# A change to a kernel

A Trainium2 kernel in raw Bass. Each change is traced through the code before it is run; then its result is given, and at the end why.

## The inputs

The reference program's inputs, by name, type and shape:

~~~text
x: float32 [32, 128, 128]
ctx_1024: float32 [32, 128, 128]
L0_attn_ddlerp_w: float32 [128, 128]
L0_attn_mix_r: float32 [128]
L0_attn_mix_k: float32 [128]
L0_attn_mix_v: float32 [128]
L0_attn_mix_g: float32 [128]
L0_attn_mix_w: float32 [128]
L0_attn_r_w: float32 [128, 128]
L0_attn_k_w: float32 [128, 128]
L0_attn_v_w: float32 [128, 128]
L0_attn_g_w: float32 [128, 128]
L0_attn_w_w: float32 [128, 128]
L0_attn_out_w: float32 [128, 128]
L0_attn_gn_weight: float32 [128]
L0_attn_gn_bias: float32 [128]
L0_xattn_wq_w: float32 [128, 1024]
L0_xattn_wq_b: float32 [1024]
L0_xattn_wk_w: float32 [128, 1024]
L0_xattn_wk_b: float32 [1024]
L0_xattn_wv_w: float32 [128, 1024]
L0_xattn_wv_b: float32 [1024]
L0_xattn_mk: float32 [1, 128, 1024]
L0_xattn_mv: float32 [1, 128, 1024]
L0_xattn_wo_w: float32 [1024, 128]
L0_xattn_wo_b: float32 [128]
L0_ffn_router_w: float32 [8, 128]
L0_ffn_w1: float32 [8, 512, 128]
L0_ffn_b1: float32 [8, 512]
L0_ffn_w2: float32 [8, 128, 512]
L0_ffn_b2: float32 [8, 128]
L1_attn_mask: int32 [2, 256]
L1_attn_Wq: float32 [128, 128]
L1_attn_Wk: float32 [128, 128]
L1_attn_Wv: float32 [128, 128]
L1_attn_gq: float32 [8]
L1_attn_bq: float32 [8]
L1_attn_gk: float32 [8]
L1_attn_bk: float32 [8]
L1_attn_Wo: float32 [128, 128]
L1_attn_bo: float32 [128]
L1_xattn_W_proj: float32 [128, 128]
L1_xattn_b_proj: float32 [128]
L1_ffn_weight: float32 [128, 128]
L1_ffn_bias: float32 [128]
L1_ffn_delta_w: float32 [128, 4]
L1_ffn_delta_act: float32 [1]
~~~

## The kernel

This version passes the check below. Parts that the changes do not touch are left out, as marked.

~~~python
from contextlib import ExitStack
import concourse.bass as bass
from concourse import mybir
F32 = mybir.dt.float32
F32R = mybir.dt.float32r
BF16 = mybir.dt.bfloat16
U32 = mybir.dt.uint32
I32 = mybir.dt.int32
ALU = mybir.AluOpType
ACT = mybir.ActivationFunctionType
AX = mybir.AxisListType
D = 128
T = 128
SEQS = 32
GS = 4
GROUPS = SEQS // GS
N = GS * T
H = 16
DH = D // H
# ... lines 20 to 22 left out
E = 8
# ... lines 24 to 35 left out
def bcast(ap, axis, n):
    shape = list(ap.shape)
    shape.insert(axis, n)
    return ap.unsqueeze(axis).to_broadcast(shape)
CAP = SEQS * T + T
TILES = 2 * SEQS * T // T + E - 1
# ... lines 42 to 52 left out
for _g in range(GROUPS - 2):
    BLOCKS += [("local", _g), ("self", _g + 2)]
BLOCKS += [("local", GROUPS - 2), ("local", GROUPS - 1)]
SELF_AT = [8 * BLOCKS.index(("self", _g)) for _g in range(GROUPS)]
LOCAL_AT = [8 * BLOCKS.index(("local", _g)) for _g in range(GROUPS)]
# ... lines 58 to 83 stand in the diff
SECOND_GATHER = (44, 52, 60, 68)
FRONT = {**{f"sum{b}": at for b, at in enumerate((40, 41, 43, 45))}, "stat0": 44, "stat1": 46, "pow": 48, "nm": 48, "xn0": 48,
         "xn1": 49, "bias": 53,
         "square": 54, "reduce": 56, "guess": 57, "inv0": 57, "inv1": 58, "inv2": 59, "kn": 60, "qn": 61}
SECOND_SUMS = {0: 49, 1: 57, 2: 65, 3: TILES + 1}
SECOND_STATS = {58: [0, 1], 66: [2], TILES + 1: [3]}
FRONT_TURNED = {51: ("dx", 0), 52: ("qk", 0), 53: ("qk", 1), 54: ("v", 0),
                **{62 + 2 * b: ("kt", b) for b in range(GS)}, **{63 + 2 * b: ("qt", b) for b in range(GS)}}
LOCAL = {"load": -10, "e_stat0": -8, "e_stat1": -4, "e_stat2": -2, "e_stat3": 0, "e_nm0": -7, "e_nm1": -3, "e_nm2": -1,
         "e_nm3": 1, "e0": -6, "e1": -2, "e2": 0, "e3": 4, "v0": -3, "v1": -1, "v2": 1, "v3": 3,
         **{f"ft_stat{b}": 10 + 2 * b for b in range(GS)}, "ft_eps0": 12, "ft_nm0": 13, "ft_eps1": 16, "ft_nm1": 17,
         "quant0": 18, "quant1": 20, "quant2": 21, "quant3": 23, "ft_bias": 19, "ft": 24, "fmm": 25, "sum": 25, "store": 26}
# ... lines 96 to 103 stand in the diff
    g, r = divmod(slot - offset, SLOTS)
    return g if r == 0 and 0 <= g < GROUPS else None
def self_at(slot, name):
    for g, start in enumerate(SELF_AT):
        offset = SELF[name]
        if g and slot == SELF_BY_SLOT.get(g, {}).get(name, None if offset is None else start + offset):
            return g
    return None
def local_at(slot, name):
    for g, start in enumerate(LOCAL_AT):
        if slot == start + (LOCAL_EDGE if g in (0, GROUPS - 2, GROUPS - 1) else LOCAL)[name]:
# ... lines 115 to 147 left out
SEMS = (
# ... lines 149 to 157 left out
    "m_tab", "m_zd", "in_m0", "in_m1", "in_m2", "in_m3", "in_m4", "in_m5",
    "st_m0", "st_m1", "st_m2", "st_m3",
    "m_xt", "m_xc", "m_w", "m_up", "m_ht", "m_dn", "m_y", "m_fr", "m_fr_read",
    "m_pad", "in_g",
# ... lines 162 to 168 stand in the diff
    "h_wo", "h_add",
)
def decoder(nc, d):
    ctx = ExitStack()
    with ctx:
        S = {n: ctx.enter_context(nc.semaphore(n)) for n in SEMS}
        P = ctx.enter_context(nc.psum_tensor("P", [128, 8, 512], F32))
        xs = nc.dram_tensor("scr_xs", (ROWS, D), F32, kind="Internal").ap()
        ys = nc.dram_tensor("scr_ys", (TILES * T, D), F32, kind="Internal").ap()
        xres = nc.dram_tensor("scr_x", (SEQS, T, D), F32, kind="Internal").ap()
        def sb(name, shape, dt=F32):
            return ctx.enter_context(nc.sbuf_tensor(name, shape, dt))
        ident = sb("ident", [128, 128])
        identb = sb("identb", [128, 128], BF16)
        maskb = sb("maskb", [128, 2, 128], BF16)
# ... lines 184 to 186 left out
        wD = sb("wD", [128, 3 * 128])
        wDo = sb("wDo", [128, 128])
        gbs = sb("gbs", [128, 8])
        wE = sb("wE", [128, 128])
# ... lines 191 to 311 left out
        def sb_shared(name, words):
            return shared.enter_context(nc.sbuf_tensor(name, [128, words], F32, side="right"))
# ... lines 314 to 329 left out
        def first_phase():
            own = ExitStack()
            def sb1(name, shape, dt=F32):
                return own.enter_context(nc.sbuf_tensor(name, shape, dt))
# ... lines 334 to 352 left out
            KT = kt_w2.rearrange("p (c n) -> p c n", n=N + MEM)
# ... lines 354 to 385 left out
            def filled(name, g):
                return b7[name, g] + 1
# ... lines 388 to 409 left out
            def unit(i):
                g, u = divmod(i, SLOTS)
                if g == GROUPS - 1 and u >= 8:
                    return g, 2 + u % 2, u // 2 - 4
                return g, u // 4, u % 4
# ... lines 415 to 433 left out
            def scores(i):
# ... lines 435 to 440 left out
            def sync_program(sp):
# ... lines 442 to 444 left out
                for s in range(FIRST, LAST):
# ... lines 446 to 521 left out
                    for half, after in ((0, UNITS - 8), (1, UNITS)):
                        if s == after:
                            sp.wait_ge(S["b_s"], after)
                            e0, e1 = half * E // 2, (half + 1) * E // 2
# ... lines 526 to 586 left out
            def tensor_program(pe):
# ... lines 588 to 598 left out
                def bank7_free(name, g):
                    if b7[name, g]:
                        pe.wait_ge(S["b7_read"], b7[name, g])
# ... lines 602 to 611 left out
                for s in range(FIRST, LAST):
# ... lines 613 to 618 left out
                    if 0 <= s < UNITS:
# ... lines 620 to 624 left out
                        for cc in range(2):
                            for hh in range(2):
                                part, c = slice(64 * hh, 64 * hh + 64), 2 * hq + cc
                                keys = KT[part, c, :].rearrange("p (m k) -> p m k", k=T)[:, b:GS + 1:GS - b, :]
                                m = nc.tensor.matmul(scores(s)[:, hh, cc * KEYS:(cc + 1) * KEYS], QT[part, c, b * T:(b + 1) * T],
                                                     keys, start=True, stop=True)
                        m.then_inc(S["b_s"], 1)
                    i = s - LAG_PT
                    if 0 <= i < UNITS:
# ... lines 634 to 640 left out
                        for kb in range(2):
                            for h in range(4):
                                k = 4 * kb + h
                                for half in range(2):
                                    part = slice(64 * half, 64 * half + 64)
# ... lines 646 to 734 left out
                    if chunk:
                        g, c, keys = chunk
# ... lines 737 to 749 left out
                    if chunk:
                        g, b, half = chunk
# ... lines 752 to 761 left out
                    if chunk:
                        g, b, half = chunk
# ... lines 764 to 791 left out
            def scalar_program(act):
                act.wait_ge(S["su_half"], 1)
                nc.scalar.activation(rs[:, 0, 0:GS], mhalf[:, :], ACT.Tanh)
                def got(name, g):
                    act.wait_ge(S["b7"], filled(name, g))
# ... lines 797 to 804 left out
                for s in range(FIRST, LAST):
# ... lines 806 to 903 left out
                    if chunk:
                        g, c, keys = chunk
# ... lines 906 to 940 left out
            def vector_program(dve):
# ... lines 942 to 968 left out
                for s in range(FIRST, LAST):
                    chunk = v_chunk(s - 1)
                    if chunk:
                        g, b, half = chunk
                        part = slice(half * 512, (half + 1) * 512)
# ... lines 974 to 979 left out
                    if chunk:
                        g, b, half = chunk
# ... lines 982 to 1097 left out
                    if g is not None:
                        home = xb[:, g % 3, :, :]
# ... lines 1100 to 1139 left out
                    if chain:
                        c, g, lo, hi = chain
                        gt, eq = g_gt[:, lo:hi, :, :], g_eq[:, lo:hi, :, :]
                        two, its, part = sel[:, lo:hi, :], lg[:, lo:hi, :], rank[:, lo:hi, :]
# ... lines 1144 to 1214 left out
        def homes_of_groups():
            def sb_home(name, shape):
                return ctx.enter_context(nc.sbuf_tensor(name, shape, F32))
# ... lines 1218 to 1221 left out
        def second_phase(homes):
            own = ExitStack()
            def sb2(name, shape, dt=F32):
                return own.enter_context(nc.sbuf_tensor(name, shape, dt))
            w1, w2, b1, b2 = r8_w1, kt_w2[:, 0:E * F], mixing[:, 0:E * D], mixing[:, 8 * N:8 * N + E * D]
            qS, kS, vD, xb, ya, yb, xnD, xTd, qkv, qkq, hn3 = homes
# ... lines 1228 to 1279 left out
            def pool_program(pool):
                def gather(g, k):
# ... lines 1282 to 1369 left out
                nc.tensor.transpose(P[0:3, 7, 0:128], vals[:, :], ident[:, :]).then_inc(S["m_turn"], 1)
# ... lines 1371 to 1388 left out
            def scalar_program(act):
# ... lines 1390 to 1415 left out
                e1, = table(mybir.EngineType.Activation, 1, 0, (E - 1) * D, 1)
                for t in range(TILES):
# ... lines 1418 to 1420 left out
                    for c in range(FC):
                        m = nc.scalar.activation(hT[:, t % 3, c, :], P[:, 2 + t % 2, c * 128:(c + 1) * 128], ACT.Gelu,
                                                 bias=b1[:, bass.ds(e1 + c, 1)])
                    m.then_inc(S["m_ht"], 1)
                    if t + 1 < TILES:
                        e1, = table(mybir.EngineType.Activation, 1, t + 1, (E - 1) * D, 1)
# ... lines 1427 to 1437 left out
            def vector_program(dve):
# ... lines 1439 to 1456 left out
                nc.vector.tensor_scalar(vals[:, 0:1], its_expert, float(F), None, ALU.mult).then_inc(S["m_vals"], 1)
                nc.vector.tensor_scalar(vals[:, 1:2], its_expert, float(D), None, ALU.mult).then_inc(S["m_vals"], 1)
# ... lines 1459 to 1493 left out
                        nc.vector.tensor_copy(slot_out[:, :, :], step).then_inc(S["m_out"], 1)
# ... lines 1495 to 1511 left out
                def front(t):
# ... lines 1513 to 1537 left out
                    for k, name, dst in ((1, "kn", kS), (0, "qn", qS[:, 0])):
                        if t == FRONT[name]:
                            dve.wait_ge(S["d_inv"], 1)
                            dve.wait_ge(S["m_pad"], 8)
                            nc.vector.tensor_tensor(dst[:, :, :, 0:DH], qkv[:, 0, :, k * 128:(k + 1) * 128]
                                                    .rearrange("p b (h c) -> p b h c", c=DH),
                                                    bcast(y3[:, :, k * H:(k + 1) * H], 3, DH), ALU.mult)\
                              .then_inc(S["d_qkn"], 1)
                def copied(t):
# ... lines 1547 to 1549 left out
                    nc.vector.tensor_copy(xT[:, t % 3, :], P[:, t % 2, 0:128]).then_inc(S["m_xc"], 1)
                e2 = {}
# ... lines 1552 to 1556 left out
                for t in range(TILES + 2):
                    k = t - 2
                    if k >= 0:
# ... lines 1560 to 1562 left out
                        nc.vector.tensor_tensor(yt[:, k % STORES, :], P[:, 6 + k % 2, 0:128], b2[:, bass.ds(e2.pop(k), D)],
                                                ALU.add).then_inc(S["m_y"], 1)
# ... lines 1565 to 1575 left out
        def third_phase(homes):
            own = ExitStack()
            def sb3(name, shape, dt=F32):
                return own.enter_context(nc.sbuf_tensor(name, shape, dt))
            qS, kS, vD, xb, ya, yb, xnD, xTd, qkv, qkq, hn = homes
# ... lines 1581 to 1587 left out
            mx = sb3("mx", [128, 2, H])
            mxT = sb3("mxT", [H, T])
            et = sb3("et", [128, 4, 2, 4, T])
            ot = sb3("ot", [128, 2, 2, T])
            on3 = sb3("on3", [128, 2, 128])
            oTh = sb3("oTh", [128, 2, 128])
            xf = sb3("xf", [128, GS, 128])
            xfT = sb3("xfT", [128, N])
            q3 = [sb3(f"q{k}", [128, GS, 128]) for k in range(3)]
# ... lines 1597 to 1624 stand in the diff
                return slice(GS * g, GS * g + GS)
            def home(g):
                return xb[:, g % HOMES, :, :]
            def home_loads(g):
                return 16 * (len(range(g % HOMES, TILES, LOADS)) + 1)
            def key_loads(g):
                return 16 * (4 * GS * (g // 2 + 1) + g % 2)
            def unit(u):
                kind, g = BLOCKS[u // 8]
                return kind == "local", g, (u % 8) // 2, u % 2
            def pass_of(u):
                return u // 2
# ... lines 1637 to 1644 left out
            def adds_until(s):
                return max(min(s - 8, UNITS_H) // 2, 0)
            def sync_program(sp):
                sp.wait_ge(S["m_y"], TILES)
                for k in range(STORES):
                    sp.wait_ge(S[f"st_m{k}"], 16 * len(range(k, TILES, STORES)))
# ... lines 1651 to 1655 left out
                for s in range(FIRST_H, LAST_H):
# ... lines 1657 to 1676 left out
                    if g is not None:
                        sp.wait_ge(S["h7_read"], filled("fmm", g))
# ... lines 1679 to 1682 left out
            def pool_program(pool):
                for s in range(FIRST_H, LAST_H):
# ... lines 1685 to 1713 left out
                    if g is not None:
                        pool.wait_ge(S["d_xn"], GS * g + GS)
                        nc.gpsimd.tensor_tensor(home(g), home(g), bcast(bias4[:, 1, :], 1, GS), ALU.add)\
                          .then_inc(S["d_xb"], 1)
                    for b in range(GS):
# ... lines 1719 to 1722 left out
                        if g is not None:
# ... lines 1724 to 1732 left out
                            nc.gpsimd.tensor_tensor(home(g)[:, b, :], home(g)[:, b, :], bias4[:, 2, :], ALU.add)\
                              .then_inc(S["e_xb"], 1)
# ... lines 1735 to 1743 left out
            def tensor_program(pe):
                def bank7_free(name, g):
                    if h7[name, g]:
                        pe.wait_ge(S["h7_read"], h7[name, g])
# ... lines 1748 to 1753 left out
                def operands(s, middle):
                    g = self_at(s, "dxt")
                    if g is not None and (("dxt", g) in MIDDLE) == middle:
                        bank7_free("dxt", g)
                        pe.wait_ge(S["d_xn"], GS * g + GS)
                        turn(bank7, xnD).then_inc(S["h7"], 1)
                    for b in range(GS):
                        g = self_at(s, f"kt{b}")
                        if g is not None and ((f"kt{b}", g) in MIDDLE) == middle:
                            bank7_free(f"kt{b}", g)
                            pe.wait_ge(S["d_qkn"], 2 * g + 1)
                            turn(bank7, quads(kS[:, b])).then_inc(S["h7"], 1)
                        g = self_at(s, f"qt{b}")
                        if g is not None and ((f"qt{b}", g) in MIDDLE) == middle:
                            bank7_free(f"qt{b}", g)
                            pe.wait_ge(S["d_qkn"], 2 * g + 2)
                            turn(bank7, quads(qS[:, g % 2, b])).then_inc(S["h7"], 1)
                    for b in range(GS):
                        g = local_at(s, f"e{b}")
                        if g is not None and ((f"e{b}", g) in MIDDLE) == middle:
# ... lines 1774 to 1782 stand in the diff
                for s in range(FIRST_H, LAST_H):
                    def score(u, a, k):
# ... lines 1785 to 1791 stand in the diff
                        keys = kTe[:, g % 2] if local else kTd[g % 2]
                        cols, part = slice(b * T, (b + 1) * T), slice(64 * r + 32 * k, 64 * r + 32 * k + 32)
                        return nc.tensor.matmul(scoresT[:, k, a, :], keys[part, a, cols], queries(local, g)[part, a, cols],
                                                start=True, stop=True)
# ... lines 1796 to 1807 stand in the diff
                            pe.wait_ge(S[f"in_kt{g % 2}"], key_loads(g))
                        elif g:
                            pe.wait_ge(S["h7_read"], max(filled(f"{name}{b}", g) for name in ("kt", "qt")))
                    if 0 <= u < UNITS_H:
                        pe.wait_ge(S["in_q"], 16 * (pass_of(u) + 1))
                        if u:
                            pe.wait_ge(S["h_exp"], u)
                    for a in range(4):
                        if 0 <= s < UNITS_H:
# ... lines 1817 to 1819 left out
                                m.then_inc(S["h_s"], 1)
                        if 0 <= u < UNITS_H:
                            score_turned(u, a, 0)
# ... lines 1823 to 1828 stand in the diff
                        local, g, b, r = unit(u)
                        pe.wait_ge(S["h_sel"], u + 1)
                        if u:
                            pe.wait_ge(S["h_ot"], u)
                        pe.wait_ge(S["h_q2"], min(s, UNITS_H) // 2)
                        if s >= 9:
                            pe.wait_ge(S["h_oth"], min(s - 7, UNITS_H) // 2)
                        if local:
                            pe.wait_ge(S["e_vm"], GS * g + b + 1)
                        elif g:
                            pe.wait_ge(S["h7_read"], filled("v", g))
                        v = vE if local else vD[:, g % 2]
                        for t in range(2):
                            for j in range(4):
                                m = nc.tensor.matmul(pv_bank[32 * j:32 * j + 32, t * T:(t + 1) * T],
# ... lines 1844 to 1869 stand in the diff
                        n = pass_of(u)
                        pe.wait_ge(S["h_on"], n + 1)
                        pe.wait_ge(S["h_ot"], min(s - 5, UNITS_H))
# ... lines 1873 to 1897 stand in the diff
                        pe.wait_ge(S["h7_read"], filled("dxt", g))
                        for b in range(GS):
                            m = nc.tensor.matmul(bank7[:, b * T:(b + 1) * T], xTd[:, b * T:(b + 1) * T], wD[:, 256:384],
                                                 start=True, stop=True)
                        m.then_inc(S["h7"], 1)
                    operands(s, False)
                    g = local_at(s, "ft")
                    if g is not None:
                        bank7_free("ft", g)
                        pe.wait_ge(S["f_xq"], g + 1)
                        turn(bank7, xf).then_inc(S["h7"], 1)
                    g = local_at(s, "fmm")
                    if g is not None:
                        bank7_free("fmm", g)
                        pe.wait_ge(S["h7_read"], filled("ft", g))
                        for b in range(GS):
# ... lines 1914 to 1921 stand in the diff
                def turned_rows(s, middle):
                    g = self_at(s, "dxt")
                    if g is not None and (("dxt", g) in MIDDLE) == middle:
                        got("dxt", g)
                        nc.scalar.copy(xTd[:, :], bank7).then_inc(S["h7_read"], 1)
                def operands(s, middle):
                    for b in range(GS):
                        g = self_at(s, f"kt{b}")
                        if g is not None and ((f"kt{b}", g) in MIDDLE) == middle:
                            got(f"kt{b}", g)
                            if g >= 2:
                                act.wait_ge(S["h_st"], SELF_AT[g - 2] + 2 * b + 2)
                            nc.scalar.activation(kTd[g % 2][:, :, b * T:(b + 1) * T],
                                                 bank7.rearrange("p (a n) -> p a n", a=4), ACT.Identity,
                                                 bias=gbs[:, 5:6], scale=gbs[:, 2:3]).then_inc(S["h7_read"], 1)
                        g = self_at(s, f"qt{b}")
                        if g is not None and ((f"qt{b}", g) in MIDDLE) == middle:
# ... lines 1939 to 1941 left out
                            nc.scalar.activation(qTd[g % 2][:, :, b * T:(b + 1) * T],
                                                 bank7.rearrange("p (a n) -> p a n", a=4), ACT.Identity,
                                                 bias=gbs[:, 1:2], scale=gbs[:, 0:1]).then_inc(S["h7_read"], 1)
                    for b in range(GS):
                        g = local_at(s, f"e{b}")
                        if g is not None and ((f"e{b}", g) in MIDDLE) == middle:
                            got(f"e{b}", g)
                            if g:
                                act.wait_ge(S["h_st"], LOCAL_AT[g - 1] + 2 * b + 2)
# ... lines 1951 to 1956 stand in the diff
                        for k in range(STORES):
                            act.wait_ge(S[f"st_m{k}"], 16 * len(range(k, TILES, STORES)))
                        nc.scalar.copy(kTe[:, 0, :, :].rearrange("p a n -> p (a n)"),
                                       mask4[:, 1:2].to_broadcast([128, 4 * N])).then_inc(S["m_pad"], 1)
                    n = s // 2 - 1
                    if s % 2 == 0 and 0 <= n < UNITS_H // 2:
                        local, g, b, r = unit(2 * n)
# ... lines 1964 to 1966 left out
                        nc.scalar.copy(mxT[:, :], mx_bank).then_inc(S["h_q2"], 1)
                        act.wait_ge(S["h_q2"], n + 1)
                        act.dma_start(queries(local, g)[DH:128:32, :, b * T:(b + 1) * T],
                                      mxT[:, :]).then_inc(S["in_q"], 16)
                    turned_rows(s, True)
                    u = s - 3
                    if 0 <= u < UNITS_H:
                        act.wait_ge(S["h_st"], u + 1)
# ... lines 1975 to 1980 stand in the diff
                        n = pass_of(u)
                        act.wait_ge(S["h_tr"], n + 1)
                        if n >= 2:
                            act.wait_ge(S["h_wo"], n - 1)
                        nc.scalar.copy(oTh[:, n % 2, :], oT_bank).then_inc(S["h_oth"], 1)
                    u = s - 5
                    if 0 <= u < UNITS_H:
                        act.wait_ge(S["h_pv"], u + 1)
                        if u >= 2:
# ... lines 1990 to 2010 stand in the diff
                        if g >= 2:
                            act.wait_ge(S["h_pv"], SELF_AT[g - 2] + 8)
                        else:
                            copied(act)
                        nc.scalar.copy(vD[:, g % 2, :, :, 0:DH], bank7.rearrange("p (b h c) -> p b h c", b=GS, c=DH))\
                          .then_inc(S["h7_read"], 1)
                    operands(s, False)
                    g = local_at(s, "ft")
                    if g is not None:
                        got("ft", g)
# ... lines 2021 to 2031 stand in the diff
                    if g is not None:
                        act.wait_ge(S["d_v"], g + 1)
                        nc.scalar.activation(hn[:, 1, :], hn[:, 0, :].bitcast(I32), ACT.Exp, bias=root[:, 0:1],
                                             scale=-0.5 * LN2 / 2.0 ** 23).then_inc(S["d_gs"], 1)
                    for b in range(GS):
                        g = local_at(s, f"e_nm{b}")
                        if g is not None:
                            act.wait_ge(S["e_nm"], GS * g + b + 1)
                            if g:
                                act.wait_ge(S["h7"], filled(f"e{b}", g - 1))
# ... lines 2042 to 2045 left out
                    for k in range(2):
                        g = self_at(s, f"xn{k}")
                        if g is not None:
                            act.wait_ge(S["d_nm"], g + 1)
                            if g >= 2:
                                act.wait_ge(S["h7"], filled("dxt", g - 1))
                            for b in (2 * k, 2 * k + 1):
                                ln_scale(act, 0, b, home(g)[:, b, :], xnD[:, b, :], "d_xn")
                    for k in range(2):
                        g = local_at(s, f"ft_nm{k}")
                        if g is not None:
                            act.wait_ge(S["f_nm"], 2 * g + k + 1)
                            if g:
                                act.wait_ge(S["h7"], filled("ft", g - 1))
                            for b in (2 * k, 2 * k + 1):
                                ln_scale(act, 2, b, home(g)[:, b, :], xf[:, b, :], "f_xn")
            def vector_program(dve):
# ... lines 2063 to 2066 left out
                for s in range(FIRST_H, LAST_H):
                    if 0 <= s < UNITS_H:
                        local, g, b, r = unit(s)
                        dve.wait_ge(S["h_s"], s + 1)
# ... lines 2071 to 2088 stand in the diff
                        dve.wait_ge(S["d_qkn"], 2 * g)
                        link(dve, nc.vector.tensor_reduce(v3, qkq[:, :, :].rearrange("p b (g c) -> p b g c", c=DH), AX.X, ALU.add))
                        nc.vector.tensor_scalar(v, v, 1.0 / DH, LN_EPS, ALU.mult, ALU.add).then_inc(S["d_v"], 1)
                    for k in range(2):
# ... lines 2093 to 2097 left out
                    for k, name in ((1, "kn"), (0, "qn")):
                        g = self_at(s, name)
                        if g is not None:
                            dve.wait_ge(S["d_inv"], g + 1)
                            if k:
                                dst = kS[:, :, :, 0:DH]
                                if g >= 2:
                                    dve.wait_ge(S["h7"], filled("kt3", g - 1))
                            else:
                                dst = qS[:, g % 2, :, :, 0:DH]
                                if g >= 2:
                                    if g > 2:
                                        dve.wait_ge(S["h7"], queries_turned("qt", g - 2))
# ... lines 2111 to 2114 left out
                            nc.vector.tensor_tensor(dst, qkv[:, g % 2, :, k * 128:(k + 1) * 128]
                                                    .rearrange("p b (h c) -> p b h c", c=DH),
                                                    bcast(y3[:, :, k * H:(k + 1) * H], 3, DH), ALU.mult)\
                              .then_inc(S["d_qkn"], 1)
# ... lines 2119 to 2130 left out
                    for b in range(GS):
                        g = self_at(s, f"sum{b}")
                        if g is not None:
# ... lines 2134 to 2137 left out
                            for k, (rows_of, gate) in enumerate(((ya, gate_a), (yb, gate_b))):
                                nc.vector.scalar_tensor_tensor(
                                    out=home(g)[:, b, :], in0=rows_of[:, b, :], scalar=gate[:, at:at + 1],
                                    in1=home(g)[:, b, :], op0=ALU.mult, op1=ALU.add).then_inc(S["d_cmb"], 1)
# ... lines 2142 to 2155 left out
                            if k == 3:
                                m.then_inc(S["f_xq"], 1)
                    g = local_at(s, "sum")
                    if g is not None:
# ... lines 2160 to 2179 stand in the diff
        homes = homes_of_groups()
        second = second_phase(homes)
        shared.close()
        third = third_phase(homes)
# ... lines 2184 to 2253 left out
~~~

## The check

Each version is built for the chip and then run in the instruction-level simulator with its race detector on. The run must end, and the outputs must be finite and agree with the reference within bounds. A version can fail by a data race, a semaphore race, a deadlock, NaN or inf, wrong values, a read of memory that it has not written, or a refusal by the build. The simulator fills memory that was never written with NaN and refuses most reads of bytes that still belong to an earlier tile.

## Change 1, to the kernel above

~~~diff
--- before.py
+++ after.py
@@ -58,26 +58,26 @@
 UNITS_H = 8 * len(BLOCKS)
 SELF = {"load": -44, **{f"gather{k}": 2 * k - 48 for k in range(2 * GS)},
         "sum0": -40, "sum1": -38, "sum2": -30, "sum3": -29, "stat0": -28, "stat1": -27, "nm": -26, "xn0": -26, "xn1": -26,
-        "dxt": -25, "bias": -25, "qk0": -24, "qk1": -23, "qk2": -22, "qk3": -21, "square": -21, "v": -19, "reduce": -20,
+        "dxt": -25, "bias": -25, "qk0": -23, "qk1": -21, "square": -21, "v": -19, "reduce": -20,
         "guess": -19, "inv0": -18, "inv1": -16, "kn": -14, "qn": -13,
-        "qp": None, "kt0": -13, "qt0": -12, "kt1": -11, "kt2": -7, "qt2": -6, "qt1": -5, "kt3": -2, "qt3": -1}
+        "kt0": -13, "qt0": -12, "kt1": -11, "kt2": -7, "qt2": -6, "qt1": -5, "kt3": -2, "qt3": -1}
 SELF_BY_SLOT = {
     1: {"load": None, **{f"gather{k}": None for k in range(2 * GS)},
         "sum0": None, "sum1": None, "sum2": None, "sum3": None, "stat0": None, "stat1": -2, "nm": -1, "xn0": -1, "xn1": -1,
-        "dxt": 1, "bias": 7, "qk0": None, "qk1": None, "qk2": None, "qk3": None, "qp": 2, "square": 2, "v": 3,
+        "dxt": 1, "bias": 7, "qk0": 2, "qk1": 2, "square": 2, "v": 3,
         "reduce": 3, "guess": 3, "inv0": 4, "inv1": 4, "kn": 5, "qn": 6,
         "kt0": 6, "qt0": 7, "kt1": 7, "qt1": 8, "kt2": 9, "qt2": 10, "kt3": 11, "qt3": 12},
     2: {**{f"gather{k}": k // 2 for k in range(2 * GS)},
         "sum0": 2, "sum1": 2, "sum2": 6, "sum3": 7, "stat0": 8, "stat1": 8, "nm": 9, "xn0": 9, "xn1": 10,
-        "dxt": 11, "bias": 11, "qk0": 12, "qk1": 13, "qk2": 14, "qk3": 15, "square": 15, "v": 13, "reduce": 16,
+        "dxt": 11, "bias": 11, "qk0": 13, "qk1": 15, "square": 15, "v": 17, "reduce": 16,
         "guess": 17, "inv0": 18, "inv1": 19, "kn": 20, "qn": 21,
         "kt0": 21, "qt0": 22, "kt1": 23, "qt1": 24, "kt2": 25, "qt2": 26, "kt3": 27, "qt3": 28},
     3: {**{f"gather{k}": 9 + k for k in range(2 * GS)},
         "sum0": 12, "sum1": 14, "sum2": 19, "sum3": 20, "stat0": 14, "stat1": 20, "nm": 21, "xn0": 21, "xn1": 22,
-        "dxt": 23, "bias": 23, "qk0": 24, "qk1": 25, "qk2": 26, "qk3": 27, "square": 27, "v": 25, "reduce": 28, "guess": 29,
+        "dxt": 23, "bias": 23, "qk0": 25, "qk1": 27, "square": 27, "v": 29, "reduce": 28, "guess": 29,
         "inv0": 30, "inv1": 31, "kn": 34, "qn": 35,
         "kt0": 35, "qt0": 36, "kt1": 37, "qt1": 38, "kt2": 39, "kt3": 40, "qt2": 41, "qt3": 42},
-    4: {**{f"gather{k}": 17 + k for k in range(2 * GS)}, "sum0": 23, "sum1": 24, "stat0": 29},
+    4: {**{f"gather{k}": 17 + k for k in range(2 * GS)}, "sum0": 23, "sum1": 24, "stat0": 29, "qk0": 33, "qk1": 34},
     5: {"sum0": 35, "sum1": 40},
 }
 FIRST_GATHER = 37
@@ -96,8 +96,8 @@
 LOCAL_EDGE = {**LOCAL, **{f"{name}{b}": at + 2 * b for b in range(GS)
                           for name, at in (("e_stat", -6), ("e_nm", -5), ("v", -2))},
               "e0": -4, "e1": -2, "e2": 0, "e3": 2, "ft_eps0": 15, "ft_nm0": 16}
-BANK7_H = ("dxt", "qp", "v", "kt0", "qt0", "kt1", "qt1", "kt2", "qt2", "kt3", "qt3", "e0", "e1", "e2", "e3", "ft", "fmm")
-MIDDLE = (("qt0", 1), ("kt3", 1), ("qt3", 1), ("kt1", 2), ("kt2", 2), ("qt0", 3), ("kt1", 3), ("kt3", 3), ("qt2", 3),
+BANK7_H = ("dxt", "qk0", "qk1", "v", "kt0", "qt0", "kt1", "qt1", "kt2", "qt2", "kt3", "qt3", "e0", "e1", "e2", "e3", "ft", "fmm")
+MIDDLE = (("qk0", 1), ("kt3", 2), *[(_name, _g) for _name in ("kt2", "qt1") for _g in range(4, GROUPS - 1)], ("qt0", 1), ("kt3", 1), ("qt3", 1), ("kt1", 2), ("kt2", 2), ("qt0", 3), ("kt1", 3), ("kt3", 3), ("qt2", 3),
           ("qt3", 3), ("qt2", 2), ("e2", 7))
 FIRST_H, LAST_H = -2, UNITS_H + 21
 def group_at(slot, offset):
@@ -162,7 +162,7 @@
     "h7", "h7_read", "in_ctk0", "in_ctk1",
     "in_kt0", "in_kt1", "st_o0", "st_o1",
     "d_cmb", "d_mv", "d_ve", "d_rs", "d_nm", "d_xn", "d_xb", "d_sq", "d_v", "d_gs", "d_inv", "d_qkn", "su_g",
-    "m_vals", "m_turn", "m_xb", "m_out", "qk", "qk_read", "p_qp", "p_qp_read",
+    "m_vals", "m_turn", "m_xb", "m_out",
     "e_mv", "e_nm", "e_xn", "e_xb", "e_vm",
     "f_mv", "f_nm", "f_xn", "f_yb", "f_xq",
     "h_s", "h_max", "h_t", "h_q2", "in_q", "h_st", "h_exp", "h_sel", "h_pv", "h_ot", "h_back", "h_on", "h_tr", "h_oth",
@@ -1597,28 +1597,25 @@
             small = [sb3(f"qs{k}", [128, GS * NB]) for k in range(3)]
             ri3 = sb3("ri3", [128, 16])
             root = sb3("root", [128, 1])
-            h7, qk_use, qk_before = {}, {}, {}
+            h7 = {}
             for s in range(FIRST_H, LAST_H):
                 for middle in (True, False):
                     for name in BANK7_H:
                         g = (self_at if name in SELF else local_at)(s, name)
                         if g is not None and ((name, g) in MIDDLE) == middle:
                             h7[name, g] = len(h7)
-                qk_before[s] = len(qk_use)
-                for b in range(GS):
-                    g = self_at(s, f"qk{b}")
-                    if g:
-                        qk_use[b, g] = len(qk_use)
-                qk_before[s + 1] = len(qk_use)
             bank7 = P[:, 7, :]
-            scores = P[:, 0:2, :].rearrange("p k (m n) -> p k m n", m=4)
+            SCORE_BANKS = (0, 1, 6)
             scoresT = P[:, 2:4, :].rearrange("p k (m n) -> p k m n", m=4)
             pv_bank = P[:, 5, 0:2 * T]
             oT_bank = P[:, 5, 2 * T:3 * T]
             mx_bank = P[0:H, 5, 3 * T:4 * T]
             wo_bank = P[:, 4, 0:T]
-            qk_bank = P[:, 4, 2 * T:4 * T]
-            turned = P[:, 6, :]
+            turned = P[:, 4, T:T + H * (DH + 1)]
+            def score_bank(s, k):
+                return P[:, SCORE_BANKS[(2 * s + k) % 3], :]
+            def half(s, k):
+                return 2 * s + k + 1
             def filled(name, g):
                 return h7[name, g] + 1
             def rows(g):
@@ -1774,9 +1771,20 @@
                             bank7_free(f"e{b}", g)
                             pe.wait_ge(S["e_xn"], GS * g + b + 1)
                             turn(bank7, quads(xnE[:, b])).then_inc(S["h7"], 1)
+                def products(s, middle):
+                    for k in range(2):
+                        g = self_at(s, f"qk{k}")
+                        if g and ((f"qk{k}", g) in MIDDLE) == middle:
+                            bank7_free(f"qk{k}", g)
+                            pe.wait_ge(S["h7_read"], filled("dxt", g))
+                            for i in range(2):
+                                b = 2 * k + i
+                                m = nc.tensor.matmul(bank7[:, 256 * i:256 * i + 256], xTd[:, b * T:(b + 1) * T], wD[:, 0:256],
+                                                     start=True, stop=True)
+                            m.then_inc(S["h7"], 1)
                 def maxima(n):
                     if 0 <= n < UNITS_H // 2:
-                        pe.wait_ge(S["h_max"], 2 * n + 2)
+                        pe.wait_ge(S["h_max"], half(2 * n + 1, 1))
                         if n >= 2:
                             pe.wait_ge(S["h_ot"], 2 * n - 3)
                         nc.tensor.transpose(mx_bank, mx[:, n % 2, :], ident[:, :]).then_inc(S["h_t"], 1)
@@ -1785,7 +1793,7 @@
                         local, g, b, r = unit(u)
                         q, keys = queries(local, g), kTe[:, g % 2] if local else kTd[g % 2]
                         cols, part = slice(b * T, (b + 1) * T), slice(64 * r + 32 * k, 64 * r + 32 * k + 32)
-                        return nc.tensor.matmul(scores[:, k, a, :], q[part, a, cols], keys[part, a, cols], start=False,
+                        return nc.tensor.matmul(score_bank(u, k)[:, a * T:(a + 1) * T], q[part, a, cols], keys[part, a, cols], start=False,
                                                 stop=(a == 3))
                     def score_turned(u, a, k):
                         local, g, b, r = unit(u)
@@ -1796,12 +1804,14 @@
                     u = s - 3
                     if 0 <= s < UNITS_H:
                         local, g, b, r = unit(s)
-                        if s:
-                            pe.wait_ge(S["h_max"], s)
-                        else:
+                        if s == 0:
                             pe.wait_ge(S["m_fr_read"], len(FRONT_TURNED))
                         for k in range(2):
-                            nc.tensor.matmul(P[:, k, :], identb[:, :], bcast(maskb[:, local, :], 1, 4),
+                            if half(s, k) == 3:
+                                pe.wait_ge(S["m_y"], TILES)
+                            if half(s, k) > 3:
+                                pe.wait_ge(S["h_max"], half(s, k) - 3)
+                            nc.tensor.matmul(score_bank(s, k), identb[:, :], bcast(maskb[:, local, :], 1, 4),
                                              start=True, stop=False)
                         if local:
                             pe.wait_ge(S["h7_read"], filled(f"e{b}", g))
@@ -1823,6 +1833,9 @@
                             m = score_turned(u, a, 1)
                             if a == 3:
                                 m.then_inc(S["h_st"], 1)
+                        if a == 1 and s % 2 == 0:
+                            maxima(s // 2 - 1)
+                    products(s, True)
                     operands(s, True)
                     u = s - 5
                     if 0 <= u < UNITS_H:
@@ -1844,26 +1857,28 @@
                                                      v[:, b, head_at(r, t, j), :], et[:, u % 4, j % 2, 2 * t + j // 2, :],
                                                      start=True, stop=True)
                         m.then_inc(S["h_pv"], 1)
-                    for b in range(GS):
-                        g = self_at(s, f"qk{b}")
-                        if g:
-                            pe.wait_ge(S["h7_read"], filled("dxt", g))
-                            if qk_use[b, g]:
-                                pe.wait_ge(S["qk_read"], qk_use[b, g])
-                            if adds_until(s):
-                                pe.wait_ge(S["h_add"], adds_until(s))
-                            nc.tensor.matmul(qk_bank, xTd[:, b * T:(b + 1) * T], wD[:, 0:256], start=True,
-                                             stop=True).then_inc(S["qk"], 1)
+                    u = s - 8
+                    if 0 <= u < UNITS_H and u % 2:
+                        n = pass_of(u)
+                        pe.wait_ge(S["h_oth"], n + 1)
+                        if n:
+                            pe.wait_ge(S["h_add"], n)
+                        if u + 1 < UNITS_H:
+                            pe.wait_ge(S["h_on"], n + 1)
+                        nc.tensor.matmul(wo_bank, oTh[:, n % 2, :], (wE if unit(u)[0] else wDo)[:, :], start=True,
+                                         stop=True).then_inc(S["h_wo"], 1)
                     u = s - 6
                     if 0 <= u < UNITS_H:
                         pe.wait_ge(S["h_ot"], u + 1)
                         if u >= 2 and u % 2 == 0:
                             pe.wait_ge(S["h_on"], u // 2)
-                        if u == 0:
-                            pe.wait_ge(S["p_qp_read"], 1)
+                            if adds_until(s):
+                                pe.wait_ge(S["h_add"], adds_until(s))
                         for t in range(2):
-                            m = nc.tensor.transpose(turned.rearrange("p (t a r x) -> p t r a x", t=2, a=2, r=2)[:, t, u % 2],
-                                                    ot[:, u % 2, t, :], ident[:, :])
+                            m = nc.tensor.matmul(turned.rearrange("p (t a r j x) -> p t r a j x", t=2, a=2, r=2, j=2)[:, t, u % 2],
+                                                 ot[:, u % 2, t, :],
+                                                 ident[:, :].rearrange("p (a j x) -> p a j x", a=2, j=2)[:, :, :, 0:DH + 1],
+                                                 start=True, stop=True)
                         m.then_inc(S["h_back"], 1)
                     u = s - 7
                     if 0 <= u < UNITS_H and u % 2:
@@ -1873,25 +1888,7 @@
                         if n:
                             pe.wait_ge(S["h_oth"], n)
                         nc.tensor.transpose(oT_bank, on3[:, n % 2, :], ident[:, :]).then_inc(S["h_tr"], 1)
-                    u = s - 8
-                    if 0 <= u < UNITS_H and u % 2:
-                        n = pass_of(u)
-                        pe.wait_ge(S["h_oth"], n + 1)
-                        if qk_before[s + 1]:
-                            pe.wait_ge(S["qk_read"], qk_before[s + 1])
-                        if n:
-                            pe.wait_ge(S["h_add"], n)
-                        nc.tensor.matmul(wo_bank, oTh[:, n % 2, :], (wE if unit(u)[0] else wDo)[:, :], start=True,
-                                         stop=True).then_inc(S["h_wo"], 1)
-                    g = self_at(s, "qp")
-                    if g is not None:
-                        bank7_free("qp", g)
-                        pe.wait_ge(S["h7_read"], filled("dxt", g))
-                        for b in range(GS):
-                            m = nc.tensor.matmul(P[:, 7 - b // 2, b % 2 * 256:b % 2 * 256 + 256], xTd[:, b * T:(b + 1) * T],
-                                                 wD[:, 0:256], start=True, stop=True)
-                            if b % 2:
-                                m.then_inc(S[("h7", "p_qp")[b // 2]], 1)
+                    products(s, False)
                     g = self_at(s, "v")
                     if g:
                         bank7_free("v", g)
@@ -1914,8 +1911,6 @@
                             m = nc.tensor.matmul(bank7[:, b * T:(b + 1) * T], xfT[:, b * T:(b + 1) * T], wqT[:, :],
                                                  start=True, stop=True)
                         m.then_inc(S["h7"], 1)
-                    if s % 2:
-                        maxima(s // 2)
             def scalar_program(act):
                 def got(name, g):
                     act.wait_ge(S["h7"], filled(name, g))
@@ -1951,6 +1946,15 @@
                             nc.scalar.activation(qTe[:, :, b * T:(b + 1) * T],
                                                  bank7.rearrange("p (a n) -> p a n", a=4), ACT.Copy,
                                                  scale=gbs[:, 6:7]).then_inc(S["h7_read"], 1)
+                def products(s, middle):
+                    for k in range(2):
+                        g = self_at(s, f"qk{k}")
+                        if g and ((f"qk{k}", g) in MIDDLE) == middle:
+                            got(f"qk{k}", g)
+                            if k == 0:
+                                act.wait_ge(S["d_qkn"], 2 * (g - 1))
+                            nc.scalar.copy(qkv[:, g % 2, 2 * k:2 * k + 2, :].rearrange("p b n -> p (b n)"), bank7)\
+                              .then_inc(S["h7_read"], 1)
                 for s in range(FIRST_H, LAST_H):
                     if s == 0:
                         act.wait_ge(S["m_y"], TILES)
@@ -1975,6 +1979,7 @@
                         if u >= 4:
                             act.wait_ge(S["h_pv"], u - 3)
                         nc.scalar.activation(et[:, u % 4, :, :, :], scoresT, ACT.Exp).then_inc(S["h_exp"], 1)
+                    products(s, True)
                     operands(s, True)
                     u = s - 7
                     if 0 <= u < UNITS_H and u % 2:
@@ -1990,21 +1995,8 @@
                             act.wait_ge(S["h_back"], u - 1)
                         nc.scalar.copy(ot[:, u % 2, :, :].rearrange("p t q -> p (t q)"), pv_bank)\
                           .then_inc(S["h_ot"], 1)
-                    for b in range(GS):
-                        g = self_at(s, f"qk{b}")
-                        if g:
-                            act.wait_ge(S["qk"], qk_use[b, g] + 1)
-                            if b == 0:
-                                act.wait_ge(S["d_qkn"], 2 * (g - 1))
-                            nc.scalar.copy(qkv[:, g % 2, b, :], qk_bank).then_inc(S["qk_read"], 1)
                     turned_rows(s, False)
-                    g = self_at(s, "qp")
-                    if g is not None:
-                        got("qp", g)
-                        nc.scalar.copy(qkv[:, g % 2, 0:2, :].rearrange("p b n -> p (b n)"), bank7).then_inc(S["h7_read"], 1)
-                        act.wait_ge(S["p_qp"], 1)
-                        nc.scalar.copy(qkv[:, g % 2, 2:4, :].rearrange("p b n -> p (b n)"), turned)\
-                          .then_inc(S["p_qp_read"], 1)
+                    products(s, False)
                     g = self_at(s, "v")
                     if g:
                         got("v", g)
@@ -2021,11 +2013,7 @@
                         nc.scalar.copy(xfT[:, :], bank7).then_inc(S["h7_read"], 1)
                     g = self_at(s, "square")
                     if g is not None:
-                        if g >= 2:
-                            act.wait_ge(S["qk_read"], qk_use[GS - 1, g] + 1)
-                        else:
-                            act.wait_ge(S["p_qp_read"], 1)
-                            act.wait_ge(S["h7_read"], filled("qp", g))
+                        act.wait_ge(S["h7_read"], filled("qk1", g))
                         act.wait_ge(S["d_inv"], g)
                         nc.scalar.activation(qkq[:, :, :], qkv[:, g % 2, :, :], ACT.Square).then_inc(S["d_sq"], 1)
                     g = self_at(s, "guess")
@@ -2071,18 +2059,32 @@
                         n = pass_of(s)
                         if n >= 2:
                             dve.wait_ge(S["h_t"], n - 1)
-                        nc.vector.tensor_reduce(mx[:, n % 2, 8 * r:8 * r + 8].rearrange("p (k a) -> p k a", k=2), scores,
-                                                AX.X, ALU.max, negate=True).then_inc(S["h_max"], 1)
+                        for k in range(2):
+                            nc.vector.tensor_reduce(mx[:, n % 2, 8 * r + 4 * k:8 * r + 4 * k + 4],
+                                                    score_bank(s, k).rearrange("p (a n) -> p a n", a=4),
+                                                    AX.X, ALU.max, negate=True).then_inc(S["h_max"], 1)
                     u = s - 6
                     if 0 <= u < UNITS_H and u % 2:
                         n = pass_of(u)
                         dve.wait_ge(S["h_back"], u + 1)
                         if n >= 2:
                             dve.wait_ge(S["h_tr"], n - 1)
-                        heads = turned.rearrange("p (h c) -> p h c", c=32)
+                        heads = turned.rearrange("p (h c) -> p h c", c=DH + 1)
                         link(dve, nc.vector.reciprocal(ri3[:, :], heads[:, :, DH]))
                         nc.vector.tensor_tensor(on3[:, n % 2, :].rearrange("p (h c) -> p h c", c=DH), heads[:, :, 0:DH],
                                                 bcast(ri3[:, :], 2, DH), ALU.mult).then_inc(S["h_on"], 1)
+                    u = s - 8
+                    if 0 <= u < UNITS_H and u % 2:
+                        local, g, b, r = unit(u)
+                        n = pass_of(u)
+                        dve.wait_ge(S["h_wo"], n + 1)
+                        if local:
+                            dve.wait_ge(S["e_xb"], GS * g + b + 1)
+                        else:
+                            dve.wait_ge(S["d_xb"], g + 1)
+                        nc.vector.tensor_tensor(home(g)[:, b, :], home(g)[:, b, :], wo_bank, ALU.add)\
+                          .then_inc(S["h_add"], 1)
+                        dve.wait_ge(S["h_add"], n + 1)
                     g = self_at(s, "reduce")
                     if g is not None:
                         dve.wait_ge(S["d_sq"], g + 1)
@@ -2160,20 +2162,6 @@
                         dve.wait_ge(S["f_yb"], g + 1)
                         dve.wait_ge(S["h7"], filled("fmm", g))
                         nc.vector.tensor_tensor(home(g), home(g), b3(bank7), ALU.add).then_inc(S["h7_read"], 1)
-                    u = s - 8
-                    if 0 <= u < UNITS_H and u % 2:
-                        local, g, b, r = unit(u)
-                        n = pass_of(u)
-                        dve.wait_ge(S["h_wo"], n + 1)
-                        if qk_before[s + 1]:
-                            dve.wait_ge(S["qk_read"], qk_before[s + 1])
-                        if local:
-                            dve.wait_ge(S["e_xb"], GS * g + b + 1)
-                        else:
-                            dve.wait_ge(S["d_xb"], g + 1)
-                        nc.vector.tensor_tensor(home(g)[:, b, :], home(g)[:, b, :], wo_bank, ALU.add)\
-                          .then_inc(S["h_add"], 1)
-                        dve.wait_ge(S["h_add"], n + 1)
             own.close()
             return sync_program, pool_program, tensor_program, scalar_program, vector_program
         first = first_phase()
~~~

### Trace

1. Hunks in order.
- SELF, SELF_BY_SLOT: qk0..3 and qp become qk0, qk1, with new slots for v.
- BANK7_H, MIDDLE: qk0, qk1 join bank 7's order.
- SEMS: qk, qk_read, p_qp, p_qp_read go.
- Third-phase setup: qk_use goes; scores rotate over banks 0, 1, 6; `turned` moves to bank 4 columns T onward.
- Tensor: products(), maxima moved and its wait changed, score waits, output projection moved before the turn-back, the turn-back becomes matmuls.
- Scalar: products(), square's wait.
- Vector: two h_max increments per unit; h_add block moved up.

2. Shapes of `turned`. `P[:, 4, T:T + H * (DH + 1)]` with H=16, DH=8 is 144 columns, 128..271, inside 512. Output view `(t a r j x)` with t=a=r=j=2 gives x=9, and 16*9=144. Indexing t and u%2 leaves [p, a, j, 9] with steps 36, 9, 1. Since r is fixed, a strides 2*2*9=36. The moving operand `ident` as (a=2, j=2, x=32), cut to 0:9, gives [128, 2, 2, 9], the same 36 elements. Head blocks sit at 32-row pitch of `ot`, as `pv_bank[32 * j:32 * j + 32, ...]` writes them, so j=0..3 splits into (a, j). The product ot.T @ ident[:, cols] selects rows 32*(2a+j)+x.

3. Does the head order stay? Previously `(t a r x)` had x=64, that is two 32-wide heads; the flat head order is (t, a, r, j) then c. Now it is the same with c=9. The vector side reads `c=DH + 1` with `heads[:, :, DH]` as the sum. Agreement holds, and the product with an identity in fp32 is legal. If rows of ot outside 0..8 of each quadrant held NaN, the matmul would mix them with zero weight: 0*NaN. The old transpose took all 128 rows too, and `pv_bank[32 * j:32 * j + 32` is written by v with 32 columns per head; v's padding columns are zeroed in omitted lines ("m_pad"). The scores similarly use padded 32-row operands. The old transpose did not sum, however, so the turn-back itself now relies on finite padding too: v's columns feed PV as the stationary operand with an output of 32 partitions, and v pads are memset targets on the evidence of "m_pad"; the exact lines are left out.

4. Bank 4 sharing: wo_bank (0..127) and turned (128..271). start=True clears the whole bank's bits on the quadrants, but every matmul here is a single start=True/stop=True write, so no accumulation is lost. Concurrency in the bank: Tensor writes wo while Vector reads turned, or Tensor writes turned while Vector reads wo.
- wo for u=s-8 waits `h_on >= n+1` when u+1 < UNITS_H. At s=9, u=1, n=0: h_on>=1, so the read of pass 0 is over. At s, turned was last written at slot s-1 for unit s-7, an even unit, whose reader comes later with its odd unit s-6. Pass n = (s-9)/2 covers units s-9, s-8. At s=9 turned holds unit 2 (slot 8), whose write waited h_on>=1. Vector's next read of turned needs `h_back >= u+1` for u=s-6=3, which Tensor emits after wo in the same slot. So no turned read runs during wo.
- For the last: u=UNITS_H-1, no further h_on wait, s=UNITS_H+7; on3's transpose for that pass ran at slot s-1 with `h_on >= n+1`. Closed by program order.

5. Turned writes against Vector's wo read. At s=9 the sequence is wo(pass 0), then turned for u=3 (odd). Vector's h_add for pass 0 reads wo_bank at its slot 9. Does Tensor's odd turn wait for h_add? The wait `if adds_until(s): pe.wait_ge(S["h_add"], adds_until(s))` is now nested in `if u >= 2 and u % 2 == 0`. For odd u there is no h_add wait. The Tensor write of turned (u=3, slot 9) into bank 4 thus follows wo directly, with only `h_ot >= 4`. Meanwhile Vector in slot 9: first the u=s-6=3 block, which waits `h_back >= 4`, then the u=s-8=1 block reading wo_bank. Vector's program order puts the add after the wait on h_back>=4, incremented by that very turned matmul. So the odd turn has completed before Vector reads wo. Closed by `dve.wait_ge(S["h_back"], u + 1)`.

6. Even turn, s=10, u=4: adds_until(10)=min(2,..)//2=1, waits h_add>=1, and h_on>=2. So Vector's reads of wo pass 0 and turned pass 1 are finished. Then s=11: wo pass 1 waits h_on>=2, h_add>=1. Deadlock check: the on3 of pass 1 (Vector slot 9) precedes the h_add of pass 0, so h_on and h_add arrive in slot 9. Vector's h_back>=4 needs Tensor's turn in slot 9, after wo in slot 9, which needs h_oth>=1 (Scalar slot 8: u=s-7=1) and h_on>=1 (Vector slot 7). No cycle. At the end, s=UNITS_H+7, turn u=UNITS_H+1 does not exist.

7. The first turn: s=6, u=0 had `p_qp_read` for bank 6; bank 4's second-phase use (hT matmuls into banks 2..5) needs to be over. Tensor wrote them; Scalar's Gelu readers precede `m_y >= TILES`. Score unit 0, k=... half(s,k)=2s+k+1: s=0 gives 1, 2; s=1,k=0 gives 3, bank SCORE_BANKS[2]=6, with `m_y >= TILES`, releasing bank 6's `P[:, 6 + k % 2, 0:128]`. Bank 4 at slot 6 follows. The m_fr_read wait at s == 0 is kept.

8. Score bank rotation. Half h uses bank (h-1)%3, and its overwrite waits h_max>=h-3. Slot s: halves 2s+1, 2s+2. Vector increments in order, so h_max = half count. The mask for k=1 is written before the score matmuls. Accumulation uses start=False after the start=True mask in that bank only, so the third bank is not touched. `score_turned` uses banks 2, 3. Vector waits `h_s >= s+1`, which fires after both k. Closed.

9. maxima(n): wait half(2n+1,1)=4n+4, the total after unit 2n+1. It is now called at slot s even with n=s//2-1, inside `for a`, at a==1. At s=2, n=0: h_max>=4, units 0 and 1, already scored; Vector needs only h_s>=2. Its bank is 5, mx_bank columns 384..511. Previously called at the end of slot 1. Bank 5 is shared with pv_bank and oT_bank; the moved write at slot s now sits before slot s's PV rather than after slot s-1's late transposes.

10. Which reader of bank 5 could run then? At s=10, n=4: waits `h_ot >= 2n-3 = 5`. Tensor by then has emitted PV for u=4 (slot 9), and h_ot>=5 means Scalar's copy of PV u=4 is complete. The oT read: on3 transpose `oT_bank` at slot 9 is for u=s-7=2? u odd is needed, so transposes are in even slots: slot 8, u=1, n=0. Its reader is Scalar's h_oth>=1; Tensor's wo at slot 9 waited `h_oth >= n+1 = 1`. So both are read before slot 10. Also mx_bank's own reader: pass 3 was transposed in slot 8 and Scalar's copy gives h_q2.

11. Is mx_bank's previous copy waited for? At slot s=9 PV waits `h_q2 >= min(s, UNITS_H)//2 = 4`, passes 0..3 done. Then maxima at slot 10 follows. Early: n=1 at s=4, no h_ot wait; PV has not yet started (s=5), and pass 0's copy of mx_bank: Tensor's score_turned at slot 3 waits `in_q >= 16*(pass_of(0)+1)`, so the copy is done. PV at slot 10 waits h_q2>=5, pass 4, transposed in slot 10 earlier: Scalar's copy at s=10 for n=s//2-1=4. No cycle, since Scalar's copy precedes its slot-10 h_ot copy. For n=2, s=6: h_ot>=1, PV u=0 copied. Last: s=UNITS_H gives n=UNITS_H/2-1, called though no scores exist; whether `if a == 1` sits outside the `if 0 <= s` is shown by its indentation under `for a`. Closed.

12. Does the maxima delay starve queries? score_turned(u=s-3) at even s needs pass_of(s-3). At s=4, u=1, pass 0, made at slot 2. At s=5, u=2, pass 1, made at slot 4. u=s-3 at s=3 needs pass 0. Within slot s=4, a=0's score_turned precedes maxima but needs only pass 0. Closed. Vector overwrite of mx waits `h_t >= n-1`: pass 2 at s=4 waits h_t>=1, slot 2. No cycle; the score wait at s=4 needs h_max>=half-3=6, slot 2's Vector.

13. qk on bank 7. Order h7 enumerates middle names first in BANK7_H order, then the rest; Tensor emits products(True), operands(True), ..., products(False), v, operands(False). dxt is first in BANK7_H and emitted where? In `operands`, after v. Slots of dxt with qk: g=1 dxt 1, qk0 2 (middle), qk1 2. g=2: 11, 13, 15. Could dxt (non-middle) share a slot with another group's qk or v? g=1 starts at SELF_AT[1]: absolute slots matter only for collisions; BLOCKS' head is left out.

14. Default offsets for g>=4: dxt -25, qk0 -23, qk1 -21, v -19, kt0 -13. SELF_AT step is 16 in steady state, so mod 16: dxt 7, qk0 9, qk1 11, v 13, kt0 3, qt0 4, kt1 5, kt2 9, qt2 10, qt1 11, kt3 14, qt3 15. qk0 of g+1 meets kt2 of g at 9: MIDDLE carries kt2 for g 4..6. qk1 meets qt1 at 11: MIDDLE carries qt1. So kt2 goes first, then qk0 late; two fills per slot, and Scalar emits in the same middle split.

15. Group 4's override, qk0 33 and qk1 34, in slots absolute (`slot == SELF_BY_SLOT...`). SELF_AT[4]: BLOCKS alternates local, self, so with self 2 at some index i, SELF_AT[4] = SELF_AT[2]+32. Group 2's own kt3 is at 27 and default -2, suggesting SELF_AT[2] about 24-32; then SELF_AT[4] is 56-64 and default dxt -25 is 31-39. The head of BLOCKS is not printed; slots such as kt0 6 for group 1 and 21 for group 2 fit two opening self blocks, that is SELF_AT 0, 8, 24, 40, 56. Under that, group 4's dxt is 31, qk0 33, qk1 34, v 37, square 35; group 3's kt0 at 35 is thereby avoided and its kt1 at 37 is middle.

16. The remaining early collisions, on that layout:
- Slot 25: kt2 of 2 (middle) with qk0 of 3.
- Slot 27: kt3 of 2, newly in MIDDLE, with qk1 of 3.
- Slot 23: kt1 of 2 (middle) with dxt of 3.
- Local e fills fall at 10, 14, 0, 4 mod 16, ft at 8, fmm at 9; qk0, qk1 and v fall at 1, 3, 5.

Each colliding pair is split across the middle, and Tensor and Scalar use the same split.

17. Data waits of products. Scalar's write of qkv[g % 2] waits `d_qkn >= 2*(g-1)`, so group g-2's kn and qn have read it. Square follows products(False) on Scalar and waits `filled("qk1", g)`, which covers qk0 by bank order. xTd is rewritten only after `got("dxt", g+1)`, a fill issued after v of g (17 before 23, 29 before 31). Group 1's slot 2 runs qk0, Scalar's early copy, then qk1 late: no cycle.

18. Moved add: Vector now adds wo before reduce, sums and statistics of the slot, and still ends with `dve.wait_ge(S["h_add"], n + 1)`. ft_stat b at +10+2b follows the add of unit 2b+1 at +9+2b. e_xb and d_xb come from earlier slots, so no wait points forward.

19. Nothing found fails. The riskiest new access is the odd turn-back into bank 4 beside wo_bank; Vector's `h_back` wait ahead of the add closes it, and adds_until closes the even turn. What stays unseen is the zeroing of v's pads and the head of BLOCKS. The forecast is a pass.

Verdict before the run: it passes the check (chance of passing: 77 in 100).

### Result

The version passed the check. It also gave the right result on a Trainium2 chip.

## Why change 1 passed

A near version failed with a data race:

~~~text
PsumBankConflict: PSUM bank conflict (core 0): DVE READ(P) and the earlier PE WRITE(P) both use PSUM bank 6, partitions 0-31, and nothing orders them: the earlier instruction is PE instruction #5064 and engine DVE is only synchronized with PE instructions through #5053.
Prior Instruction I-13600 :  PE Matmult out=[dt.float32@P_set+3072:[[4096, 128], [1, 512]]] in=[dt.bfloat16@maskb_set:[[256, 128], [0, 4], [1, 128]], dt.bfloat16@identb_set:[[128, 128], [1, 128]]] start_tensor_calc=True stop_tensor_calc=False tile_size=(128, 128) tile_position=(0, 0) 
[cut]
~~~

From that version to this one:

~~~diff
--- before.py
+++ after.py
@@ -1808,4 +1808,6 @@
                             pe.wait_ge(S["m_fr_read"], len(FRONT_TURNED))
                         for k in range(2):
+                            if half(s, k) == 3:
+                                pe.wait_ge(S["m_y"], TILES)
                             if half(s, k) > 3:
                                 pe.wait_ge(S["h_max"], half(s, k) - 3)
~~~

The change makes bank 6 a score bank: `SCORE_BANKS = (0, 1, 6)`. By `half(s, k)`, half 3 (s=1, k=0) is the first mask matmul there. The second phase's vector loop has just used that bank: it adds `P[:, 6 + k % 2, 0:128]` for k = 0 to 70 (TILES = 64 + 7 = 71), so its last tile is even and lies in bank 6. Halves 1 to 3 have no `h_max` wait, and `m_fr_read` covers the front's turns, not these adds.

The line that holds it is `pe.wait_ge(S["m_y"], TILES)` under `if half(s, k) == 3`. Each such add ends in `.then_inc(S["m_y"], 1)`, so 71 means that every one of those reads of banks 6 and 7 is over. Later writes follow in the PE's own stream.

The near version lacks only this wait. Its message names the mask matmul, at `P_set+3072` = 6 × 512 with `maskb_set`, and an unordered DVE read of bank 6. The message does not print the DVE instruction; it is likely the last tile's add.

Before the change, bank 6 was first written in the third phase by `qp`, behind `filled("dxt", g)`; that copy is Scalar's, after its own `m_y` wait at s == 0.

The Trainium skill's PSUM page gives the rule: two engines must not touch one bank and quadrant at once, reads included.

The trace in hindsight. Step 7 decided it: it quoted the `m_y` wait and the bank 6 read. Its "hT matmuls into banks 2..5" is false: the printed Gelu reads `P[:, 2 + t % 2`, banks 2 and 3. Step 12's "needs h_max>=half-3=6, slot 2's Vector" holds for k=0; k=1 needs 7, from slot 3. Step 16's "Local e fills fall at 10, 14, 0, 4 mod 16" misses LOCAL_EDGE: groups 0, 6 and 7 use offsets -4, -2, 0, 2. Its "qk0, qk1 and v fall at 1, 3, 5" fits the default offsets only: `SELF_BY_SLOT` puts them at slots 2, 2, 3 for group 1, 13, 15, 17 for group 2 and 25, 27, 29 for group 3, and puts qk1 of group 4 at 34. Its "remaining early collisions" omits slot 11, kt3 of group 1 (in MIDDLE) with dxt of group 2. Steps 3, 15 and 16 rested on left-out lines: the zeroed pads and BLOCKS' head. The pass leaves no NaN or bank 7 misorder seen in that run; the bank 4 orderings of steps 4 to 6 hold as printed.

To carry over. When a rotation of PSUM buffers gains a bank that an earlier phase used, check that the first write there waits for that phase's last reader, since the rotation's own reuse wait does not cover the first trip.
